# A change to a kernel

A Trainium2 kernel in raw Bass. Each change is traced through the code before it is run; then its result is given, and at the end why.

## The inputs

From the reference program:

~~~python
kernel_name = 'mk_metaformer_d2_conv_nchw256_r4_a414dd'
~~~

The reference program's inputs, by name, type and shape:

~~~text
x: float32 [8, 64, 16, 16]
L0_conv_w_off: float32 [27, 64, 3, 3]
L0_conv_b_off: float32 [27]
L0_conv_w: float32 [64, 64, 3, 3]
L0_conv_b: float32 [64]
L0_conv_gamma: float32 [64]
L0_conv_beta: float32 [64]
L0_conv_run_mean: float32 [64]
L0_conv_run_var: float32 [64]
L0_ffn_U_i: float32 [64, 64]
L0_ffn_V_i: float32 [64, 64]
L0_ffn_b_i: float32 [64]
L0_ffn_U_f: float32 [64, 64]
L0_ffn_V_f: float32 [64, 64]
L0_ffn_b_f: float32 [64]
L0_ffn_U_c: float32 [64, 64]
L0_ffn_V_c: float32 [64, 64]
L0_ffn_b_c: float32 [64]
L0_ffn_U_o: float32 [64, 64]
L0_ffn_V_o: float32 [64, 64]
L0_ffn_b_o: float32 [64]
L1_conv_offset_w: float32 [27, 64, 3, 3]
L1_conv_offset_b: float32 [27]
L1_conv_dcn_w: float32 [64, 64, 3, 3]
L1_ffn_router_w: float32 [8, 64]
L1_ffn_w1: float32 [8, 682, 64]
L1_ffn_w2: float32 [8, 64, 682]
L1_ffn_w3: float32 [8, 682, 64]
~~~

## The kernel

This version passes the check below. Parts that the changes do not touch are left out, as marked.

~~~python
import itertools
import math
from contextlib import ExitStack
import concourse.bass as bass
from concourse import mybir
F32 = mybir.dt.float32
F16 = mybir.dt.float16
I32 = mybir.dt.int32
ALU = mybir.AluOpType
ACT = mybir.ActivationFunctionType
AX = mybir.AxisListType
B, C, H, W = 8, 64, 16, 16
T = H * W
BQ = B // 2
COLS = BQ * T
P = 2 * C
TAPS = 9
OFF = 3 * TAPS
PW = W + 2
PADN = PW * PW
NP = 6
KG = 3
# ... lines 23 to 28 left out
RING = 3
# ... lines 30 to 33 left out
CHUNK = 256
# ... lines 35 to 40 left out
PH = PT * 128
W2B = PT + 1
W13K = 2 * PAIRS * PH // CHUNK
W2K = PAIRS * W2B * C // CHUNK
PAIRK = 2 * PH // CHUNK + W2B * C // CHUNK
# ... lines 46 to 53 stand in the diff
PRE = 3
SLOTS = (3, 4, 5, 7, 9, 10, 11, 12, 13)
MLAG = 3
# ... lines 57 to 60 left out
WTOP = 14
# ... lines 62 to 65 left out
def build(nc, x, consts, conv_w, conv_b, sample_w, bn, lstm_u, lstm_v, lstm_b, router, w13, w2, out):
    with ExitStack() as ctx:
# ... lines 68 to 71 left out
        bank = [ctx.enter_context(nc.psum_tensor(f"bank{i}", [P, 512], F32)) for i in range(8)]
        tent_c = sb("tent_c", [P, 2, 2, TAPS, 16])
        ident = sb("ident", [P, P])
        mean_w = sb("mean_w", [P, P])
        rank_c = sb("rank_c", [P, E])
        xs = sb("xs", [P, COLS])
# ... lines 78 to 80 left out
        pad = [sb(f"pad{p}", [P, PADN]) for p in range(2)]
        convw = [sb(f"convw{l}", [P, 2, NP, OFF]) for l in range(2)]
        convb = sb("convb", [OFF, 2])
        samw = [sb(f"samw{l}", [P, TAPS * C]) for l in range(2)]
        samp = [sb(f"samp{l}", [P, 2, TAPS * C], F16) for l in range(2)]
# ... lines 86 to 88 left out
        om = sb("om", [OFF, T])
        omt = [sb(f"omt{p}", [P, 2, OFF]) for p in range(2)]
# ... lines 91 to 102 left out
        csc = sb("csc", [P, 2, 2])
# ... lines 104 to 120 left out
        wpow = sb("wpow", [1, 3, 2])
# ... lines 122 to 136 left out
        epsc = sb("epsc", [P, 4])
        xrow = spare[:, 0:64].rearrange("p (b t) -> p b t", b=BQ)
        vrow, hrow, yrow = [spare[:, k * 64:k * 64 + 64] for k in range(1, 4)]
# ... lines 140 to 157 left out
        S = {}
        def s(name):
            if name not in S:
                S[name] = sem(name)
            return S[name]
# ... lines 163 to 171 left out
        for n in ("ld_const", "ld_mean", "ld_x", "ld_conv", "ld_lstm", "ld_w13", "ld_late", "ld_w2",
# ... lines 173 to 176 left out
                  "e_pads", "e_conv", "e_om", "e_turn", "e_omt", "e_sig", "e_dist", "e_far", "e_tents", "e_tent",
# ... lines 178 to 183 left out
        def early(m):
            if m < 3:
                return sq[:, m * 288:m * 288 + 288].rearrange("p (k n) -> p k n", n=16)
# ... lines 187 to 200 stand in the diff
                return 2 - m
            return 2 * m + t
        def made(l, m, t, k):
            return KG * products(l, m, t) + k + 1
        block = ctx.enter_context(nc.Block())
        @block.sync
        def _(sp):
            for hf in range(2):
                sp.dma_start(xs[hf * C:hf * C + C, :].rearrange("c (b t) -> c b t", b=BQ), x[hf])\
                    .then_inc(s("ld_x"), 16)
            sp.dma_start(convw[0][:, :, :, :], conv_w[0]).then_inc(s("ld_conv"), 16)
            sp.dma_start(convb[:, :], conv_b).then_inc(s("ld_conv"), 16)
            sp.dma_start(samw[0][:, :], sample_w[0]).then_inc(s("ld_conv"), 16)
# ... lines 214 to 217 left out
            sp.dma_start(convw[1][:, :, :, :], conv_w[1]).then_inc(s("ld_conv"), 16)
            sp.dma_start(samw[1][:, :], sample_w[1]).then_inc(s("ld_late"), 16)
# ... lines 220 to 251 left out
        def _(pe):
            def norm(l, ready, middle=None, end=None):
# ... lines 254 to 258 left out
                for j in range(8):
                    if j % 4 == 0:
                        pe.wait_ge(s(f"n{l}_sq"), j // 4 + 1)
                    mm = nc.tensor.matmul(bank[2][:, 2 * j:2 * j + 2], sq[:, j * 128:j * 128 + 128],
                                          mean_w[:, 0:P:C], start=(j == 0), stop=True, skip_group_check=True)
                mm.then_inc(s(f"n{l}_var"), 1)
# ... lines 265 to 267 left out
                for j in range(8):
                    mm = nc.tensor.transpose(bank[j // 4][:, j % 4 * 128:j % 4 * 128 + 128],
                                             sq[:, j * 128:j * 128 + 128], ident[:, :])
                    if j % 4 == 3:
                        mm.then_inc(s(f"n{l}_rt"), 1)
                if end:
                    end()
            def conv(l):
                c = f"c{l}_"
                def offsets(m, half):
# ... lines 278 to 288 left out
                    if half == 1:
                        mm.then_inc(s(c + "conv_done"), 1)
                def turn_offsets(m):
                    pe.wait_ge(s(c + "om_sb"), m + 1)
                    for t in range(l, 2):
                        mm = nc.tensor.transpose(bank[0][:, 256 + t * OFF:256 + (t + 1) * OFF],
                                                 om[:, t * 128:t * 128 + 128], ident[0:OFF, 0:OFF])
                    mm.then_inc(s(c + "omt_ps"), 1)
                def taps(m, half):
# ... lines 298 to 301 left out
                    src = flat[p][:, half * 128:half * 128 + 128]
                    for j, k0, k1 in ((0, 0, TL), (1, TL, TAPS)):
                        for part in range(2):
                            mm = nc.tensor.matmul(bank[1 + j][:, 0:(k1 - k0) * C], src,
                                                  samp[l][:, part, k0 * C:k1 * C],
                                                  start=(part == 0), stop=(part == 1))
                        mm.then_inc(s(c + "z_ps"), 1)
                def turn_weights(m, g):
                    last = TG * g + TG - 1
                    pe.wait_ge(s(c + "st_ready"), made(l, m, last // 18, last % 18 // (2 * KG)))
                    if NG * m + g >= RING:
                        pe.wait_ge(s(c + "s_low"), NG * m + g - RING + 1)
                    for k in range(TG):
                        t, tap, half = (TG * g + k) // 18, (TG * g + k) % 18 // 2, k % 2
                        mm = nc.tensor.transpose(bank[3 + g % RING][:, k * 128:k * 128 + 128],
                                                 st[m % 2][:, t, tap, half * 128:half * 128 + 128], ident[:, :])
                    mm.then_inc(s(c + "tr_done"), 1)
                def sums(m, h):
# ... lines 320 to 325 left out
                    for k in range(TG):
                        a = TG * h + k
                        t, tap, half = a // 18, a % 18 // 2, k % 2
                        lo = (2 * p + t) * 2 * C
                        for part in (shi, slo):
                            mm = nc.tensor.matmul(bank[6][:, lo:lo + 2 * C], part[:, place(p, h), k, :],
# ... lines 332 to 334 left out
                    mm.then_inc(s(c + "sz_done"), 1)
                def turn(i):
# ... lines 337 to 339 left out
                    for t in range(2):
                        for k in range(2):
                            mm = nc.tensor.matmul(bank[7][:, t * 128:t * 128 + 128],
                                                  osb[:, t, k, :, :].rearrange("p h c -> p (h c)"), ident[:, :],
                                                  start=(t == 0 and k == 0), stop=(k == 1), skip_group_check=True)
                    mm.then_inc(s(c + "out_ps"), 1)
                def last_row():
                    turn_weights(0, 0)
                    row_mean(LAST)
                    turn_weights(0, 1)
                    row_variance(LAST)
                    turn_weights(0, 2)
                if l == 1:
                    last_row()
                    pe.wait_ge(s(f"n{2 * l}_xn"), H)
# ... lines 355 to 361 stand in the diff
                turn_offsets(1)
                taps(0, 1)
                for m in range(B):
                    for g in range(NG):
                        if m + 2 < B:
                            if g < 2:
                                offsets(m + 2, g)
                            elif g == 3:
                                turn_offsets(m + 2)
                        if g == 4 and m + 1 < B:
# ... lines 372 to 400 left out
            def gates_x(r, k):
                q = r % 2
                gate, part = k // 3, k % 3
                lo = (C, 0, 2 * C)[gate]
                bk, col = (bank[5 + q], 0) if gate == 2 else (bank[3 + q], gate * 128)
# ... lines 406 to 408 left out
                else:
                    hf = part - 1
                    rhs = xn[:, :].rearrange("p (b t) -> p b t", b=BQ)[:, :, r * W:r * W + W]
                    nc.tensor.matmul(bk[0:C, col + hf * C:col + hf * C + C], lu[:, hf, lo:lo + C], rhs,
                                     start=False, stop=False, skip_group_check=True)
            def biases():
                pe.wait_ge(s("ld_lstm"), 16 * 3)
                pe.wait_ge(s("l_init"), 3)
                pe.wait_ge(s("l_scaled"), 4)
                for gate in range(3):
# ... lines 419 to 450 stand in the diff
            def spread_scales():
                pe.wait_ge(s("w_pow"), 3)
                nc.tensor.matmul(bank[1][:, 256:258], ones[:, :], wpow[:, 2, :], start=True, stop=True)\
# ... lines 454 to 457 left out
            for n in range(STEPS):
                r, t = n // W, n % W
                pe.wait_ge(s("l_h"), n + 1)
                prev = hr[:, (n - 1) % (2 * W), :]
                both = bank[3 + r % 2][0:C, 0:256].rearrange("p (k b t) -> p k t b", k=2, t=W)
                go = bank[5 + r % 2][0:C, 0:128].rearrange("p (b t) -> p t b", t=W)[:, t, :]
                nc.tensor.matmul(both[:, 0, t, :], lv[:, C:2 * C], prev, start=False, stop=True,
                                 skip_group_check=True)
                nc.tensor.matmul(both[:, 1, t, :], lv[:, 0:C], prev, start=False, stop=True,
# ... lines 467 to 472 stand in the diff
                    spread_scales()
                if t in SLOTS and r + 1 < H:
                    gates_x(r + 1, SLOTS.index(t))
                if r > 0 and t == 6:
# ... lines 477 to 486 stand in the diff
            for j in range(8):
                if j % 4 == 0:
                    pe.wait_ge(s("n3_xn"), j // 4 + 1)
                mm = nc.tensor.matmul(bank[6][:, j * 16:j * 16 + 16], xn[:, j * 128:j * 128 + 128], rw[:, :],
                                      start=(j == 0), stop=True, skip_group_check=True)
            mm.then_inc(s("m_log"), 1)
            pe.wait_ge(s("m_parts"), 2)
            U = 2 * NCH * PT
            with pe.Fori(0, PAIRS // 2) as i:
                def first(u):
# ... lines 497 to 501 left out
                    for k in range(2):
                        col = k * PH + k0
# ... lines 504 to 507 left out
                def second(u):
# ... lines 509 to 514 left out
                    for j in range(JJ):
                        lo = j % 2 * 4 * C + k * 2 * C
                        for part in (hh, hl):
                            mm = nc.tensor.matmul(bank[4 + 2 * (g % 2) + j // 2][:, lo:lo + n],
# ... lines 519 to 521 left out
                    if t == PT - 1:
                        mm.then_inc(s("m_y"), 1)
# ... lines 524 to 528 left out
            for j in range(8):
                if j % 4 == 0:
                    pe.wait_ge(s("m_sum"), j // 4 + 1)
                mm = nc.tensor.transpose(bank[6 + j // 4][:, j % 4 * 128:j % 4 * 128 + 128],
                                         sq[:, j * 128:j * 128 + 128], ident[:, :])
                if j % 4 == 3:
                    mm.then_inc(s("m_tr"), 1)
        @block.scalar
        def _(act):
            act.dma_start(mean_w[:, :], consts[:, 0:P]).then_inc(s("ld_mean"), 16)
            act.dma_start(ident[:, :], consts[:, P:2 * P]).then_inc(s("ld_mean"), 16)
            def norm(l, eps, following):
                nc.scalar.preload_act_table(ACT.Sqrt)
                for j in range(2):
                    col = slice(j * 512, j * 512 + 512)
                    act.wait_ge(s(f"n{l}_xc"), j + 1)
                    nc.scalar.activation(sq[:, col], xc[:, col], ACT.Square).then_inc(s(f"n{l}_sq"), 1)
# ... lines 546 to 549 left out
            def conv(l):
                c = f"c{l}_"
                def pads(m):
# ... lines 553 to 557 left out
                    src = pixels(xc if l else xn, own, own + C, b4).rearrange("c (y x) -> c y x", x=W)
                    for lo, x0 in ((own, 1), (other, 0)):
                        dst = pad[p][lo:lo + C, :].rearrange("c (y x) -> c y x", x=PW)
                        nc.scalar.copy(dst[:, 1 + y0:1 + H, x0:x0 + W], src[:, y0:H, :]).then_inc(s(c + "pads"), 1)
                def offsets(m):
                    act.wait_ge(s(c + "conv_done"), m + 1)
                    nc.scalar.activation(om[:, l * 128:T], bank[0][0:OFF, l * 128:T], ACT.Identity,
                                         bias=convb[:, l:l + 1]).then_inc(s(c + "om_sb"), 1)
                def turned(m):
# ... lines 567 to 570 left out
                    nc.scalar.copy(omt[p][:, l:2, :].rearrange("p t k -> p (t k)"),
                                   bank[0][:, 256 + l * OFF:256 + 2 * OFF]).then_inc(s(c + "omt_sb"), 1)
# ... lines 573 to 579 left out
                def tents(m):
# ... lines 581 to 583 left out
                    if m > 1:
                        act.wait_ge(s(c + "st_ready"), made(l, m - 2, 1, KG - 1))
                    nc.scalar.activation(tent[m % 2][:, l:2, :, :], far[:, l:2, :, :], ACT.Relu, scale=-1.0,
                                         bias=epsc[:, 2:3]).then_inc(s(c + "tents"), 1)
                def taps(m, half):
# ... lines 589 to 600 left out
                def summed(i):
# ... lines 602 to 604 left out
                    for p in range(2):
                        ins = nc.scalar.copy(osb[:, :, :, p, :],
                                             bank[6][:, p * 256:p * 256 + 256]
                                             .rearrange("p (t k c) -> p t k c", t=2, k=2))
                    ins.then_inc(s(c + "osb"), 1)
                def result(i):
# ... lines 611 to 613 left out
                    if l == 0:
                        nc.scalar.activation(ores[:, :], bank[7][:, 0:T], ACT.Relu, scale=bnw[:, 0:1],
                                             bias=bnw[:, 4:5]).then_inc(s(c + "out_sb"), 1)
                    else:
                        nc.scalar.activation(ores[:, :], bank[7][:, 0:T], ACT.Copy, scale=csc[:, 1, 1:2])\
                            .then_inc(s(c + "out_sb"), 1)
                if l == 0:
                    act.wait_ge(s("n0_xn"), 2)
                else:
                    high(0, 0)
# ... lines 624 to 630 stand in the diff
                    act.wait_ge(s("e_conv"), B)
                    act.wait_ge(s("n2_xn"), H)
                pads(0)
# ... lines 634 to 637 left out
                taps(0, 0)
# ... lines 639 to 670 left out
            nc.scalar.activation(bnw[:, 0:1], bnp[:, 3:4], ACT.Sqrt, bias=epsc[:, 1:2]).then_inc(s("bn_a"), 1)
# ... lines 672 to 676 left out
            def high_part(k):
                e, c = (2, 3, 0, 1)[k // PAIRK], k % PAIRK
                q = e % 2
                if k == 0:
                    act.wait_ge(s("w_scale"), 2)
                if k == 2 * PAIRK:
                    act.wait_ge(s("w_stored"), 96)
                if c < 2 * PH // CHUNK:
                    col = slice(c * CHUNK, c * CHUNK + CHUNK)
                    nc.scalar.activation(wh[q][:, col], w13s[:, e, col], ACT.Copy, scale=wsc[:, 0:1])\
                        .then_inc(s("w_high"), 1)
                else:
                    a = (c - 2 * PH // CHUNK) * (CHUNK // C)
                    row = slice(a, a + CHUNK // C)
                    nc.scalar.activation(w2p[q][:, row, 0, :], w2f[:, e, row, :], ACT.Copy, scale=wsc[:, 1:2])\
                        .then_inc(s("w_high"), 1)
            def lift(r, hf):
                if r >= 2:
                    act.wait_ge(s("l_res"), r - 1)
                nc.scalar.activation(hup[C * hf:C * hf + C, r % 2, :, :],
                                     hr[:, r % 2 * W:r % 2 * W + W, BQ * hf:BQ * hf + BQ].rearrange("p t b -> p b t"),
                                     ACT.Copy, scale=0.5).then_inc(s("l_up"), 1)
            def row_square(r):
                act.wait_ge(s("n2_xc"), r + 1)
                nc.scalar.activation(hrow[:, :], xrow[:, :, :].rearrange("p b t -> p (b t)"), ACT.Square)\
                    .then_inc(s("n2_sq"), 1)
            def row_seed(r):
# ... lines 704 to 735 stand in the diff
            act.wait_ge(s("l_zero"), 1)
            for n in range(STEPS):
                r, t = n // W, n % W
                both = bank[3 + r % 2][0:C, 0:256].rearrange("p (k b t) -> p k t b", k=2, t=W)[:, :, t, :]
                go = bank[5 + r % 2][0:C, 0:128].rearrange("p (b t) -> p t b", t=W)[:, t, :]
# ... lines 741 to 746 left out
                if r > 0 and 1 <= t <= 2:
                    lift(r - 1, t - 1)
                if r > 0 and t == 7:
# ... lines 750 to 763 stand in the diff
            act.wait_ge(s("l_h"), STEPS + 1)
            for hf in range(2):
                lift(H - 1, hf)
            nc.scalar.preload_act_table(ACT.Sqrt)
# ... lines 768 to 779 left out
            with act.Fori(0, PAIRS // 2) as i:
                def high(u):
                    act.wait_ge(s("m_hid"), U * i + u + 3)
                    nc.scalar.copy(hh[:, u % MR, :], hid[:, u % MR, :]).then_inc(s("m_hh"), 1)
# ... lines 784 to 791 left out
        def _(gp):
            for p in range(2):
                nc.gpsimd.memset(pad[p][:, :], 0.0).then_inc(s("zero"), 1)
            nc.gpsimd.memset(epsc[:, 0:1], 1e-6).then_inc(s("zero"), 1)
            nc.gpsimd.memset(epsc[:, 1:2], 1e-5).then_inc(s("zero"), 1)
            nc.gpsimd.memset(epsc[:, 2:3], 1.0).then_inc(s("zero"), 1)
            nc.gpsimd.memset(epsc[:, 3:4], SEED_BIAS).then_inc(s("zero"), 1)
            def conv(l):
# ... lines 800 to 817 left out
                def add(i):
# ... lines 819 to 832 left out
            gp.wait_ge(s("c1_out_ps"), BQ)
# ... lines 834 to 852 left out
        def _(dve):
# ... lines 854 to 873 left out
            def conv(l):
# ... lines 875 to 887 left out
                def tap_images(m, half):
                    for j, k0, k1 in ((0, 0, TL), (1, TL, TAPS)):
                        dve.wait_ge(s(c + "z_act"), 4 * m + 2 * half + j + 1)
                        nc.vector.scalar_tensor_tensor(
# ... lines 892 to 894 left out
                            op0=ALU.mult, op1=ALU.subtract).then_inc(s(c + "z_dve"), 1)
                def distances(m):
# ... lines 897 to 900 left out
                    nc.vector.tensor_tensor(dist[:, l:2, :, :],
                                            tent_c[:, l:2, :, :, :].rearrange("p t a k n -> p t (a k) n"),
                                            shift, ALU.add).then_inc(s(c + "dist"), 1)
                def weighted(m):
# ... lines 905 to 911 left out
                    else:
                        nc.vector.scalar_tensor_tensor(out=tentx[p][:, 1, :, :],
                                                       in0=sig[p][:, 1, :].unsqueeze(2).broadcast_to([P, TAPS, 16]),
                                                       scalar=1.0, in1=tent[p][:, 1, TAPS:2 * TAPS, :],
                                                       op0=ALU.add, op1=ALU.mult).then_inc(s(c + "tent"), 1)
                def low(m, g):
                    dve.wait_ge(s(c + "s_high"), NG * m + g + 1)
                    nc.vector.scalar_tensor_tensor(out=slo[:, place(m % 2, g), :, :].rearrange("p k n -> p (k n)"),
                                                   in0=bank[3 + g % RING][:, :], scalar=SSCALE / (1 + l),
                                                   in1=shi[:, place(m % 2, g), :, :].rearrange("p k n -> p (k n)"),
                                                   op0=ALU.mult, op1=ALU.subtract).then_inc(s(c + "s_low"), 1)
# ... lines 923 to 926 left out
                else:
# ... lines 928 to 930 left out
                    nc.vector.reciprocal(yrow[:, :], yrow[:, :]).then_inc(s("r_newton"), 1)
# ... lines 932 to 943 left out
                for m in range(B):
                    for g in range(NG):
# ... lines 946 to 951 left out
                        if g == 4 and m + 1 < B:
                            tap_images(m + 1, 0)
                        if g == 8 and m + 2 < B:
                            weighted(m + 2)
                        if g == 8 and m + 1 < B:
                            tap_images(m + 1, 1)
            def largest():
                dve.wait_ge(s("ld_conv"), 80)
                dve.wait_ge(s("ld_late"), 32)
# ... lines 961 to 976 stand in the diff
            nc.vector.memset(kept, 0.0).then_inc(s("l_init"), 1)
            nc.vector.memset(hr[:, 2 * W - 1, :], 0.0).then_inc(s("l_h"), 1)
            norm(0, largest, lambda: power("c", cpow, bank[3], KTOP))
            dve.wait_ge(s("c_bc"), 1)
            nc.vector.reciprocal(csc[:, :, 0], bank[3][:, 256:258]).then_inc(s("c_scale"), 1)
            nc.vector.tensor_scalar(csc[:, :, 1], bank[3][:, 256:258], 2.0 ** (KTOP - ZTOP) / SSCALE, None,
                                    ALU.mult).then_inc(s("c_scale"), 1)
            def split_taps(l):
                dve.wait_ge(s("c_scale"), 2)
                nc.vector.tensor_scalar(samp[l][:, 0, :], samw[l][:, :], csc[:, l, 0:1], None, ALU.mult)\
                    .then_inc(s(f"c{l}_taps"), 1)
                dve.wait_ge(s(f"c{l}_taps"), 1)
# ... lines 989 to 994 stand in the diff
            nc.vector.tensor_tensor(bnw[:, 2:3], bnw[:, 1:2], bnp[:, 0:1], ALU.mult).then_inc(s("bn_d"), 1)
            nc.vector.tensor_tensor(bnw[:, 3:4], bnp[:, 4:5], bnp[:, 2:3], ALU.subtract).then_inc(s("bn_d"), 1)
# ... lines 997 to 999 left out
            nc.vector.tensor_tensor(bnw[:, 4:5], bnw[:, 5:6], bnp[:, 1:2], ALU.add).then_inc(s("bn_d"), 1)
            dve.wait_ge(s("c_scale"), 2)
            nc.vector.tensor_tensor(bnw[:, 0:1], bnw[:, 2:3], csc[:, 0, 1:2], ALU.mult).then_inc(s("bn_d"), 1)
# ... lines 1003 to 1007 left out
            def largest_part(k):
# ... lines 1009 to 1016 left out
                nc.vector.tensor_reduce(wpart[:, k:k + 1], part, AX.X, ALU.max, apply_absolute_value=True)\
                    .then_inc(s("w_part"), 1)
            def scales(k):
                if k < 2:
# ... lines 1021 to 1032 stand in the diff
                    nc.vector.tensor_scalar(wsc[:, 4:5], wsc[:, 2:3], 1 / XSCALE, None, ALU.mult)\
                        .then_inc(s("w_fac"), 1)
                elif k == 12:
                    nc.vector.tensor_scalar(wsc[:, 5:6], wsc[:, 0:1], HSCALE / XSCALE / 4.0 ** WTOP, None, ALU.mult)\
                        .then_inc(s("w_fac"), 1)
                elif k == 13:
                    nc.vector.scalar_tensor_tensor(out=wsc[:, 6:7], in0=wsc[:, 2:3], scalar=4.0 ** WTOP / HSCALE,
# ... lines 1040 to 1044 left out
            def low_part(k):
# ... lines 1046 to 1048 left out
                if c < 2 * PH // CHUNK:
                    col = slice(c * CHUNK, c * CHUNK + CHUNK)
                    nc.vector.scalar_tensor_tensor(out=wl[q][:, col], in0=w13s[:, e, col], scalar=wsc[:, 0:1],
                                                   in1=wh[q][:, col], op0=ALU.mult, op1=ALU.subtract)
                else:
                    a = (c - 2 * PH // CHUNK) * (CHUNK // C)
                    row = slice(a, a + CHUNK // C)
                    ins = nc.vector.scalar_tensor_tensor(out=w2p[q][:, row, 1, :], in0=w2f[:, e, row, :],
                                                         scalar=wsc[:, 1:2], in1=w2p[q][:, row, 0, :],
                                                         op0=ALU.mult, op1=ALU.subtract)
                    if c == PAIRK - 1 and k < 2 * PAIRK:
                        ins.then_inc(s("w_split"), 1)
                    elif c == PAIRK - 1:
                        ins.then_inc(s(f"m_w{q}"), 48)
            xsv = xs[:, :].rearrange("p (b t) -> p b t", b=BQ)
            def residual(r):
                dve.wait_ge(s("l_up"), 2 * (r + 1))
                row = slice(r * W, r * W + W)
                nc.vector.tensor_tensor(xsv[:, :, row], xsv[:, :, row], hup[:, r % 2, :, :], ALU.add)\
                    .then_inc(s("l_res"), 1)
# ... lines 1069 to 1079 stand in the diff
                    dve.wait_ge(s("r_seed"), r + 1)
                else:
                    dve.wait_ge(s("r_newton"), 9 * r + k)
                if k % 3 == 0:
                    ins = nc.vector.tensor_tensor(hrow[:, :], yrow[:, :], yrow[:, :], ALU.mult)
                elif k % 3 == 1:
                    ins = nc.vector.tensor_tensor(hrow[:, :], hrow[:, :], vrow[:, :], ALU.mult)
                else:
                    ins = nc.vector.scalar_tensor_tensor(out=yrow[:, :], in0=hrow[:, :], scalar=1.5, in1=yrow[:, :],
                                                         op0=ALU.subtract, op1=ALU.mult)
                ins.then_inc(s("r_newton"), 1)
            def row_result(r, sign):
                dve.wait_ge(s("r_newton"), 9 * r + (9 if r < LAST else 1))
                nc.vector.scalar_tensor_tensor(out=row(xc, r), in0=xrow[:, :, :], scalar=sign,
                                               in1=yrow[:, :].rearrange("p (b t) -> p b t", b=BQ),
                                               op0=ALU.mult, op1=ALU.mult).then_inc(s("n2_xn"), 1)
            def early_distances(m):
                dve.wait_ge(s("e_omt"), m + 1)
                if m > 0:
                    dve.wait_ge(s("e_far"), m)
                shift = omt[m % 2][:, 0, 0:2 * TAPS].unsqueeze(2).broadcast_to([P, 2 * TAPS, 16])
                nc.vector.tensor_tensor(dist[:, 0, :, :], tent_c[:, 0, :, :, :].rearrange("p a k n -> p (a k) n"),
                                        shift, ALU.add).then_inc(s("e_dist"), 1)
            def early_weighted(m):
                dve.wait_ge(s("e_sig"), m + 1)
                dve.wait_ge(s("e_tents"), m + 1)
                nc.vector.scalar_tensor_tensor(out=early(m)[:, TAPS:2 * TAPS, :],
                                               in0=sig[m % 2][:, 0, :].unsqueeze(2).broadcast_to([P, TAPS, 16]),
                                               scalar=1.0, in1=early(m)[:, TAPS:2 * TAPS, :],
                                               op0=ALU.add, op1=ALU.mult).then_inc(s("e_tent"), 1)
            dve.wait_ge(s("l_init"), 3)
            for n in range(STEPS):
                r, t = n // W, n % W
                if n > 0:
                    dve.wait_ge(s("l_hc"), n)
# ... lines 1115 to 1120 stand in the diff
                                               op0=ALU.add, op1=ALU.mult).then_inc(s("l_h"), 1)
                if n < STEPS - 1:
                    dve.wait_ge(s("l_h"), n + 2)
# ... lines 1124 to 1152 stand in the diff
                    scales(n - POWER)
                for part in range(2):
                    if SPLIT[part] < n <= SPLIT[part] + 2 * PAIRK:
                        low_part(2 * PAIRK * part + n - 1 - SPLIT[part])
            residual(H - 1)
# ... lines 1158 to 1161 left out
            def col(k):
# ... lines 1163 to 1167 left out
            def note(ins):
                sm[0] += 1
                ins.then_inc(s("m_sm"), 1)
# ... lines 1171 to 1174 left out
            nc.vector.reduce_max(red[0], logits, AX.X).then_inc(s("m_max"), 1)
            dve.wait_ge(s("m_max"), 1)
            nc.vector.tensor_tensor(col(1), logits, wide(red[0]), ALU.subtract).then_inc(s("m_max"), 1)
# ... lines 1178 to 1204 left out
            with dve.Fori(0, PAIRS // 2) as i:
                def gather(g, n):
# ... lines 1207 to 1209 left out
                    for jj in range(n % 2 * 2, n % 2 * 2 + 2):
                        j, hf = g % 2 * JJ + jj, g // 2 % 2
                        mm = nc.vector.scalar_tensor_tensor(
# ... lines 1213 to 1216 left out
                    if n % 2 == 1:
                        mm.then_inc(s("m_acc"), 1)
# ... lines 1219 to 1235 left out
            for q in range(2):
                half = slice(8 * q, 8 * q + 8)
                nc.vector.tensor_tensor(sq[:, q * 512:q * 512 + 512].rearrange("p (g c) -> p g c", c=C),
                                        parts[:, half, 0, :], parts[:, half, 1, :], ALU.add).then_inc(s("m_sum"), 1)
            for q in range(2):
                dve.wait_ge(s("m_tr"), q + 1)
                nc.vector.tensor_tensor(xs[:, q * 512:q * 512 + 512], xs[:, q * 512:q * 512 + 512],
                                        bank[6 + q][:, :], ALU.add).then_inc(s("m_out"), 1)
# ... lines 1244 to 1265 left out
        side = np.stack([t for ky in range(3) for t in (w[:, :, ky, 1], zero)], 0)
# ... lines 1267 to 1309 left out
~~~

## The check

Each version is built for the chip and then run in the instruction-level simulator with its race detector on. The run must end, and the outputs must be finite and agree with the reference within bounds. A version can fail by a data race, a semaphore race, a deadlock, NaN or inf, wrong values, a read of memory that it has not written, or a refusal by the build. The simulator fills memory that was never written with NaN and refuses most reads of bytes that still belong to an earlier tile. The race detector takes semaphore waits and drains, with what follows from them, as order. Queue order serves between TensorE's matmuls and transposes, except in the row-tile case below; on another engine it does not order a compute instruction's write after an earlier compute instruction's read, whatever the distance. It also counts as data races, when nothing orders them, two engines on one PSUM bank and 32-partition quadrant, reads included; two matmuls from different row tiles of one tiling mode into one bank and quadrant; and two Pool instructions in which different Q7 cores both read or both write the same 16 partitions, the cores being counted from each operand's start partition. A wait on an engine's compute instruction covers its earlier compute instructions. Most reads of SBUF or PSUM bytes last written under another tensor's name are refused, padding included.

## Change 1, to the kernel above

~~~diff
--- before.py
+++ after.py
@@ -46,8 +46,7 @@
 MAX0 = 4
 POWER = MAX0 + W13K + W2K
 SPLIT = (POWER + 16, POWER + 30 + 2 * PAIRK)
-EARLY = 164
-STRIDE = 11
+FIRST = 160
 LAST = H - 1
 SEED_SCALE = -0.5 * math.log(2.0) / 2.0 ** 23
 SEED_BIAS = 0.5 * math.log(2.0) * (126.0 - 0.043)
@@ -187,14 +186,16 @@
             return held[:, m - 3, :, :]
         def row(t, r):
             return t[:, :].rearrange("p (b t) -> p b t", b=BQ)[:, :, r * W:r * W + W]
-        def image_step(n, k):
-            m = (n - EARLY - k) // STRIDE
-            return m if (n - EARLY - k) % STRIDE == 0 and 0 <= m < B else None
-        def offset_step(n):
-            for k in range(NP):
-                m = image_step(n, 2 + k)
+        def image_step(n, upper, lower):
+            for p, k in ((0, upper), (1, lower)):
+                if (n - FIRST - k) % W == 0 and 0 <= (n - FIRST - k) // W < BQ:
+                    return 2 * ((n - FIRST - k) // W) + p
+            return None
+        def thirds(n):
+            for k in range(2):
+                m = image_step(n, 14 + k, 17 + k)
                 if m is not None:
-                    return m, k
+                    return m, KG * k
             return None
         def products(l, m, t):
             if l == 1 and m + t == 1 and m < 2:
@@ -355,7 +356,7 @@
                 offsets(0, 0)
                 offsets(0, 1)
                 turn_offsets(0)
-                pe.wait_ge(s(c + "taps"), 2)
+                pe.wait_ge(s(c + "taps"), 2 + 2 * l)
                 taps(0, 0)
                 offsets(1, 0)
                 offsets(1, 1)
@@ -419,32 +420,45 @@
                     gates_x(0, 3 * gate)
             def row_mean(r):
                 pe.wait_ge(s("l_res"), r + 1)
-                nc.tensor.matmul(bank[2][:, 0:BQ * W], mean_w[:, :], row(xs, r), start=True, stop=True)\
+                if turned_images(r) > 0:
+                    pe.wait_ge(s("e_omt"), turned_images(r))
+                if r + 1 == POWER // W + 1:
+                    pe.wait_ge(s("w_scale"), 2)
+                nc.tensor.matmul(bank[1][:, 0:BQ * W], mean_w[:, :], row(xs, r), start=True, stop=True)\
                     .then_inc(s("n2_mean"), 1)
+            def turned_images(r):
+                return min(B, max(0, 2 * (r + 1 - FIRST // W)))
             def row_variance(r):
                 pe.wait_ge(s("n2_sq"), r + 1)
-                nc.tensor.matmul(bank[2][:, BQ * W:2 * BQ * W], mean_w[:, :], hrow[:, :], start=True, stop=True)\
+                nc.tensor.matmul(bank[1][:, BQ * W:2 * BQ * W], mean_w[:, :], hrow[:, :], start=True, stop=True)\
                     .then_inc(s("n2_var"), 1)
-            def early_offsets(m, j):
+            def early_offsets(m, k):
                 p = m % 2
-                if j == 0:
+                if k == 0:
                     pe.wait_ge(s("e_pads"), 2 * m + 2)
+                    pe.wait_ge(s("r_half"), FIRST // W + m // 2)
                     if m > 0:
+                        pe.wait_ge(s("e_om"), m)
+                    if p == 0 and m > 0:
                         pe.wait_ge(s("e_omt"), m)
                 img = pad[p][:, :].rearrange("p (y x) -> p y x", x=PW)
-                ky, kx = j // 2, 2 * (j % 2)
-                mm = nc.tensor.matmul(bank[1][0:OFF, 0:128], convw[1][:, p, j, :], img[:, ky:ky + 8, kx:kx + W],
-                                      start=(j == 0), stop=(j == NP - 1))
-                if j == NP - 1:
+                for j in range(k, k + KG):
+                    ky, kx = j // 2, 2 * (j % 2)
+                    mm = nc.tensor.matmul(bank[1][0:OFF, 256:384], convw[1][:, p, j, :], img[:, ky:ky + 8, kx:kx + W],
+                                          start=(j == 0), stop=(j == NP - 1))
+                if k + KG == NP:
                     mm.then_inc(s("e_conv"), 1)
             def early_turn(m):
                 pe.wait_ge(s("e_om"), m + 1)
-                nc.tensor.transpose(bank[1][:, 128:128 + OFF], om[:, 0:128], ident[0:OFF, 0:OFF])\
-                    .then_inc(s("e_turn"), 1)
+                if m > 0:
+                    pe.wait_ge(s("e_omt"), m)
+                nc.tensor.transpose(bank[1][:, 384 + m % 2 * OFF:384 + (m % 2 + 1) * OFF], om[:, 0:128],
+                                    ident[0:OFF, 0:OFF]).then_inc(s("e_turn"), 1)
             norm(1, [("c0_res", BQ)], biases)
             pe.wait_ge(s("n1_xn"), 2)
             def largest_weights():
                 pe.wait_ge(s("w_max"), 2)
+                pe.wait_ge(s("r_half"), POWER // W)
                 for k in range(2):
                     nc.tensor.transpose(bank[1][0:1, k * 128:k * 128 + 128], wmax[:, k:k + 1], ident[:, :])\
                         .then_inc(s("w_tr"), 1)
@@ -467,6 +481,8 @@
                                  skip_group_check=True).then_inc(s("l_gi"), 1)
                 nc.tensor.matmul(go, lv[:, 2 * C:3 * C], prev, start=False, stop=True,
                                  skip_group_check=True).then_inc(s("l_o"), 1)
+                if image_step(n, 17, 20) is not None:
+                    early_turn(image_step(n, 17, 20))
                 if n == POWER + 2:
                     largest_weights()
                 elif n == POWER + 7:
@@ -477,10 +493,8 @@
                     row_mean(r - 1)
                 elif r > 0 and t == 8:
                     row_variance(r - 1)
-                if offset_step(n):
-                    early_offsets(*offset_step(n))
-                if image_step(n, 9) is not None:
-                    early_turn(image_step(n, 9))
+                if thirds(n):
+                    early_offsets(*thirds(n))
             pe.wait_ge(s("ld_late"), 32)
             conv(1)
             norm(3, [("c1_res", BQ)])
@@ -624,7 +638,7 @@
                     row_square(LAST)
                     high(0, 1)
                     act.wait_ge(s("n2_var"), H)
-                    nc.scalar.activation(yrow[:, :], bank[2][:, BQ * W:2 * BQ * W], ACT.Sqrt, bias=epsc[:, 0:1])\
+                    nc.scalar.activation(yrow[:, :], bank[1][:, BQ * W:2 * BQ * W], ACT.Sqrt, bias=epsc[:, 0:1])\
                         .then_inc(s("n2_sd"), 1)
                     nc.scalar.preload_act_table(ACT.Tanh)
                     high(0, 2)
@@ -704,32 +718,33 @@
                 act.wait_ge(s("r_half"), r + 1)
                 nc.scalar.activation(yrow[:, :], vrow[:, :].bitcast(I32), ACT.Exp, scale=SEED_SCALE,
                                      bias=epsc[:, 3:4]).then_inc(s("r_seed"), 1)
-            def early_pads(m):
+            def early_pads(m, side):
                 p, b4 = m % 2, m // 2
                 own, other = C * p, C * (1 - p)
                 act.wait_ge(s("n2_xn"), 9)
                 if m > 1:
                     act.wait_ge(s("e_conv"), m - 1)
                 src = pixels(xc, own, own + C, b4).rearrange("c (y x) -> c y x", x=W)
-                for lo, x0 in ((own, 1), (other, 0)):
-                    dst = pad[p][lo:lo + C, :].rearrange("c (y x) -> c y x", x=PW)
-                    nc.scalar.copy(dst[:, 1:10, x0:x0 + W], src[:, 0:9, :]).then_inc(s("e_pads"), 1)
+                lo, x0 = ((own, 1), (other, 0))[side]
+                dst = pad[p][lo:lo + C, :].rearrange("c (y x) -> c y x", x=PW)
+                nc.scalar.copy(dst[:, 1:10, x0:x0 + W], src[:, 0:9, :]).then_inc(s("e_pads"), 1)
             def early_offsets(m):
                 act.wait_ge(s("e_conv"), m + 1)
-                nc.scalar.activation(om[:, 0:128], bank[1][0:OFF, 0:128], ACT.Identity, bias=convb[:, 1:2])\
+                nc.scalar.activation(om[:, 0:128], bank[1][0:OFF, 256:384], ACT.Identity, bias=convb[:, 1:2])\
                     .then_inc(s("e_om"), 1)
             def early_turned(m):
                 p = m % 2
                 if m > 1:
                     act.wait_ge(s("e_tent"), m - 1)
                 act.wait_ge(s("e_turn"), m + 1)
-                nc.scalar.copy(omt[p][:, 0, :], bank[1][:, 128:128 + OFF]).then_inc(s("e_omt"), 1)
+                nc.scalar.copy(omt[p][:, 0, :], bank[1][:, 384 + p * OFF:384 + (p + 1) * OFF]).then_inc(s("e_omt"), 1)
                 act.wait_ge(s("e_omt"), m + 1)
                 nc.scalar.activation(sig[p][:, 0, :], omt[p][:, 0, 2 * TAPS:OFF], ACT.Tanh, scale=0.5)\
                     .then_inc(s("e_sig"), 1)
-            def early_tents(m):
+            def early_far(m):
                 act.wait_ge(s("e_dist"), m + 1)
                 nc.scalar.activation(far[:, 0, :, :], dist[:, 0, :, :], ACT.Abs).then_inc(s("e_far"), 1)
+            def early_tents(m):
                 act.wait_ge(s("e_far"), m + 1)
                 nc.scalar.activation(early(m), far[:, 0, :, :], ACT.Relu, scale=-1.0, bias=epsc[:, 2:3])\
                     .then_inc(s("e_tents"), 1)
@@ -750,14 +765,17 @@
                     row_square(r - 1)
                 elif r > 0 and t == 9:
                     row_seed(r - 1)
-                if image_step(n, 0) is not None:
-                    early_pads(image_step(n, 0))
-                if image_step(n, 8) is not None:
-                    early_offsets(image_step(n, 8))
-                if image_step(n, 10) is not None:
-                    early_turned(image_step(n, 10))
-                if image_step(n, 12) is not None:
-                    early_tents(image_step(n, 12))
+                for side in range(2):
+                    if image_step(n, 10 + side, 12 + side) is not None:
+                        early_pads(image_step(n, 10 + side, 12 + side), side)
+                if image_step(n, 16, 19) is not None:
+                    early_offsets(image_step(n, 16, 19))
+                if image_step(n, 17, 20) is not None:
+                    early_turned(image_step(n, 17, 20))
+                if image_step(n, 21, 23) is not None:
+                    early_tents(image_step(n, 21, 23))
+                if image_step(n, 20, 22) is not None:
+                    early_far(image_step(n, 20, 22))
                 for part in range(2):
                     if SPLIT[part] <= n < SPLIT[part] + 2 * PAIRK:
                         high_part(2 * PAIRK * part + n - SPLIT[part])
@@ -961,16 +979,20 @@
                 for l in range(2):
                     nc.vector.tensor_reduce(cmax[:, l:l + 1], samw[l][:, :], AX.X,
                                             ALU.max, apply_absolute_value=True).then_inc(s("c_max"), 1)
-            def power(name, pw, src, top):
-                dve.wait_ge(s(f"{name}_tr"), 2)
-                nc.vector.reduce_max(pw[:, 0, :], src[0:1, 0:256].rearrange("p (k n) -> p k n", k=2), AX.X)\
-                    .then_inc(s(f"{name}_pow"), 1)
-                dve.wait_ge(s(f"{name}_pow"), 1)
-                nc.vector.tensor_scalar(pw[:, 1, :], pw[:, 0, :], 2.0 ** -100, 2.0 ** -top, ALU.max, ALU.mult)\
-                    .then_inc(s(f"{name}_pow"), 1)
-                dve.wait_ge(s(f"{name}_pow"), 2)
-                nc.vector.tensor_scalar(pw[:, 2, :].bitcast(I32), pw[:, 1, :].bitcast(I32), 0x7F800000, None,
-                                        ALU.bitwise_and).then_inc(s(f"{name}_pow"), 1)
+            def power(name, pw, src, top, steps=(0, 1, 2)):
+                for k in steps:
+                    if k == 0:
+                        dve.wait_ge(s(f"{name}_tr"), 2)
+                        ins = nc.vector.reduce_max(pw[:, 0, :], src[0:1, 0:256].rearrange("p (k n) -> p k n", k=2), AX.X)
+                    elif k == 1:
+                        dve.wait_ge(s(f"{name}_pow"), 1)
+                        ins = nc.vector.tensor_scalar(pw[:, 1, :], pw[:, 0, :], 2.0 ** -100, 2.0 ** -top,
+                                                      ALU.max, ALU.mult)
+                    else:
+                        dve.wait_ge(s(f"{name}_pow"), 2)
+                        ins = nc.vector.tensor_scalar(pw[:, 2, :].bitcast(I32), pw[:, 1, :].bitcast(I32), 0x7F800000,
+                                                      None, ALU.bitwise_and)
+                    ins.then_inc(s(f"{name}_pow"), 1)
             nc.vector.memset(ones[:, :], 1.0).then_inc(s("l_init"), 1)
             nc.vector.memset(scan_add[:, :, :], 1.0).then_inc(s("l_init"), 1)
             dve.wait_ge(s("l_init"), 2)
@@ -989,6 +1011,16 @@
                 nc.vector.scalar_tensor_tensor(out=samp[l][:, 1, :], in0=samw[l][:, :], scalar=csc[:, l, 0:1],
                                                in1=samp[l][:, 0, :], op0=ALU.mult, op1=ALU.subtract)\
                     .then_inc(s(f"c{l}_taps"), 1)
+            def split_part(k):
+                col = slice(k // 2 * 288, k // 2 * 288 + 288)
+                if k % 2 == 0:
+                    nc.vector.tensor_scalar(samp[1][:, 0, col], samw[1][:, col], csc[:, 1, 0:1], None, ALU.mult)\
+                        .then_inc(s("c1_taps"), 1)
+                else:
+                    dve.wait_ge(s("c1_taps"), k)
+                    nc.vector.scalar_tensor_tensor(out=samp[1][:, 1, col], in0=samw[1][:, col], scalar=csc[:, 1, 0:1],
+                                                   in1=samp[1][:, 0, col], op0=ALU.mult, op1=ALU.subtract)\
+                        .then_inc(s("c1_taps"), 1)
             dve.wait_ge(s("bn_a"), 1)
             nc.vector.reciprocal(bnw[:, 1:2], bnw[:, 0:1]).then_inc(s("bn_d"), 1)
             dve.wait_ge(s("bn_d"), 1)
@@ -1021,12 +1053,12 @@
                     dve.wait_ge(s("w_part"), W13K + W2K)
                     part = wpart[:, 0:W13K] if k == 0 else wpart[:, W13K:W13K + W2K]
                     nc.vector.reduce_max(wmax[:, k:k + 1], part, AX.X).then_inc(s("w_max"), 1)
-                elif k == 4:
-                    power("w", wpow, bank[1], WTOP)
-                elif k == 9:
+                elif 4 <= k < 7:
+                    power("w", wpow, bank[1], WTOP, (k - 4,))
+                elif k == 8:
                     dve.wait_ge(s("w_bc"), 1)
                     nc.vector.tensor_copy(wsc[:, 2:4], bank[1][:, 256:258]).then_inc(s("w_scale"), 1)
-                elif k == 10:
+                elif k == 9:
                     nc.vector.reciprocal(wsc[:, 0:2], bank[1][:, 256:258]).then_inc(s("w_scale"), 1)
                 elif k == 11:
                     dve.wait_ge(s("w_scale"), 2)
@@ -1069,11 +1101,11 @@
             def row_centre(r):
                 dve.wait_ge(s("n2_mean"), r + 1)
                 nc.vector.tensor_tensor(xrow[:, :, :], row(xs, r),
-                                        bank[2][:, 0:BQ * W].rearrange("p (b t) -> p b t", b=BQ), ALU.subtract)\
+                                        bank[1][:, 0:BQ * W].rearrange("p (b t) -> p b t", b=BQ), ALU.subtract)\
                     .then_inc(s("n2_xc"), 1)
             def row_half(r):
                 dve.wait_ge(s("n2_var"), r + 1)
-                nc.vector.tensor_scalar(vrow[:, :], bank[2][:, BQ * W:2 * BQ * W], 0.5, 0.5e-6, ALU.mult, ALU.add)\
+                nc.vector.tensor_scalar(vrow[:, :], bank[1][:, BQ * W:2 * BQ * W], 0.5, 0.5e-6, ALU.mult, ALU.add)\
                     .then_inc(s("r_half"), 1)
             def row_newton(r, k):
                 if k == 0:
@@ -1115,6 +1147,20 @@
                 dve.wait_ge(s("l_act"), n + 1)
                 nc.vector.tensor_tensor_scan(cell[:, :, :].rearrange("p b k -> p (b k)"),
                                              gates, scan_add[:, :, :].rearrange("p b k -> p (b k)"), 0.0, ALU.mult, ALU.add).then_inc(s("l_c"), 1)
+                if r > 0 and t == 4:
+                    residual(r - 1)
+                elif r > 0 and t == 7:
+                    row_centre(r - 1)
+                elif r > 0 and t == 9:
+                    row_half(r - 1)
+                elif 0 < r < LAST and t >= 10:
+                    row_newton(r - 1, t - 10)
+                elif r == LAST and 10 <= t < 15:
+                    row_newton(r - 1, 2 * (t - 10))
+                if r > 1 and t < 3:
+                    row_newton(r - 2, 6 + t)
+                elif r > 1 and t == 3:
+                    row_result(r - 2, -1.0)
                 dve.wait_ge(s("l_oact"), n + 1)
                 dve.wait_ge(s("l_tc"), n + 1)
                 nc.vector.scalar_tensor_tensor(out=hr[:, n % (2 * W), :], in0=tog[:, :], scalar=1.0, in1=tcell[:, :],
@@ -1124,29 +1170,16 @@
                     nc.vector.scalar_tensor_tensor(out=kept, in0=hr[:, n % (2 * W), :], scalar=0.5,
                                                    in1=cell[:, :, 2], op0=ALU.mult, op1=ALU.mult)\
                         .then_inc(s("l_hc"), 1)
-                if r > 0 and t == 4:
-                    residual(r - 1)
-                elif r > 0 and t == 6:
-                    row_centre(r - 1)
-                elif r > 0 and t == 8:
-                    row_half(r - 1)
-                elif 0 < r < LAST and t >= 9:
-                    row_newton(r - 1, t - 9)
-                elif r == LAST and 9 <= t < 12:
-                    for k in range(3):
-                        row_newton(r - 1, 3 * (t - 9) + k)
-                elif r == LAST and t == 12:
+                if r == LAST and 10 <= t < 14:
+                    row_newton(r - 1, 2 * (t - 10) + 1)
+                elif r == LAST and t == 14:
                     row_result(r - 1, -1.0)
-                if r > 1 and t < 2:
-                    row_newton(r - 2, 7 + t)
-                elif r > 1 and t == 2:
-                    row_result(r - 2, -1.0)
-                if n == EARLY - 20:
-                    split_taps(1)
-                if image_step(n, 10) is not None:
-                    early_distances(image_step(n, 10))
-                if image_step(n, 13) is not None:
-                    early_weighted(image_step(n, 13))
+                if 148 <= n < 156 and n % 2 == 0:
+                    split_part((n - 148) // 2)
+                if image_step(n, 19, 21) is not None:
+                    early_distances(image_step(n, 19, 21))
+                if image_step(n, 23, 24) is not None:
+                    early_weighted(image_step(n, 23, 24))
                 if MAX0 <= n < POWER:
                     largest_part(n - MAX0)
                 elif POWER <= n < POWER + 15:
~~~

### Trace

**1. The diff, hunk by hunk.**
- Constants: `EARLY` and `STRIDE` give way to `FIRST = 160`.
- `image_step(n, upper, lower)`: image 2q at n = 160+upper+16q, image 2q+1 at 160+lower+16q. `thirds` issues three matmuls per step.
- PE `conv`: the wait on `c1_taps` becomes 4.
- PE `row_mean` and `row_variance` move from `bank[2]` to `bank[1]`, columns 0:64 and 64:128. `row_mean` gains waits on `e_omt` and `w_scale`.
- PE `early_offsets` writes `bank[1][0:27, 256:384]`, `early_turn` writes `bank[1][:, 384+27p:411+27p]`, and `largest_weights` gains an `r_half` wait.
- PE loop: `early_turn` moves ahead of the row work.
- ACT: the last Sqrt reads `bank[1]`, `early_pads` is split by side, and `early_far` is split from `early_tents`.
- DVE: `power` runs by steps, `split_part` is new, `scales` shifts, and the row reads move to `bank[1]`. Row work moves between the scan and the `hr` write, with new t values.

**2. Step table**, n = 160+16q+k, r = 10+q for k < 16.
- Even image: pads 10 and 11, PE offsets 14 and 15, ACT offsets 16, turn and turned 17, distances 19, far 20, tents 21, weighted 23.
- Odd image: pads 12 and 13, PE offsets 17 and 18, ACT offsets 19, turn and turned 20, distances 21, far 22, tents 23, weighted 24.
- For q = 3 the last step is 232, inside the 256 steps of 16 rows by 16.

**3. Deadlock in the recurrence?** PE step n waits `l_h >= n+1`. DVE work now placed before the `hr` write must depend only on PE and ACT work of step n or earlier.
- `residual` at t=4 needs the lifts at t=1 and 2.
- `row_centre` at t=7 needs `row_mean` from PE t=6, which waits `l_res` from t=4.
- ACT `row_square` at t=7 waits `n2_xc`. DVE's centre follows the scan, which needs only `l_act` from another engine. The printed `lift` and `row_square` stand after the left-out lines 741 to 746, so whether `l_tc` is raised first is not printed. In either order the centre does not need `l_tc`.
- `row_variance` at PE t=8 gives `row_half` at DVE t=9, and `row_seed` follows at ACT t=9.
- PE `early_offsets` for m=0 at n=174 waits `r_half >= 10`. `row_half(9)` runs at n=169 as the tenth increment.
- `row_mean(10)` at n=182 waits `e_omt >= turned_images(10) = 2`, given at n=180. `row_mean(9)` needs 0, and `row_mean(13)` at n=230 needs 8, given at n=228.
- `early_turned(2)` at n=193 waits `e_tent >= 1`, given at n=183. For m=3 at n=196 it waits 2, given at n=184.
- `n2_xn >= 9` needs `row_result(8)` at n=163, before the pads at 170.

No cycle appears.

**4. Newton counts.** Row r-1 gets k=0..5 at t=10..15 and k=6..8 at t=0..2 of the next row, then the result at t=3. Row 13 finishes at r=15, t=0..3. Row 14 gets even k=0,2,4,6,8 before `hr` at t=10..14 and odd k=1,3,5,7 after it at t=10..13. The order is 0 to 8, with the result after k=8. The counts `9*r+k` hold.

**5. `hrow`, `xrow`, `vrow` reuse.** `row_square(r)` writes `hrow` after `n2_xc >= r+1`. The centre at t=7 is later on DVE than the Newton steps at t=0..2, so the wait covers them.
- The centre rewrites `xrow` after `row_result` read it at t=3. It waits `n2_mean`, which follows `l_res`, raised by `residual` at t=4, a later DVE instruction.
- `row_half` rewrites `vrow` through the same chain.
- Newton writes of `hrow` follow `r_seed`, `r_half` and `n2_var`, hence PE's read.

Each is ordered.

**6. `bank[1]` in rows 10 to 14.** The Trainium skill, "PSUM — Partial Sum Buffer", states that two engines on one bank and quadrant collide even on disjoint columns, so each neighbour needs an edge.
- `row_half(9)` then PE offsets(0): `r_half >= 10`.
- ACT offsets(0): `e_conv >= 1`. Turn(0): `e_om >= 1`. Turned(0): `e_turn >= 1`.
- PE offsets(1) at n=177, issued after turn(0), waits `e_pads >= 4`, `r_half >= 10` and `e_om >= 1`. The `e_omt` wait stands under `if p == 0 and m > 0`, so m=1 skips it.

**7. Is PE offsets(1) ordered with ACT turned(0)?** Both fall in step 177.
- The copy `nc.scalar.copy(omt[p][:, 0, :], bank[1][:, 384 + p * OFF:...])` reads all 128 partitions. The matmuls write `bank[1][0:OFF, 256:384]`, partitions 0 to 26, so both touch quadrant 0.
- The copy's only PE wait is `e_turn >= 1`, which covers the transpose and earlier PE work, not the later matmuls.
- PE's waits reach ACT only as far as `e_pads` 4 (n=173) and `e_om` 1 (n=176), both before the copy. `l_h >= 178` follows from ACT's recurrence work of step 176, also before it.
- At n=177, t=1 is not in `SLOTS`, so `gates_x` adds no wait, and neither row matmul runs.
- The passing code waited `e_omt >= m` for every m > 0, and that edge is gone for odd m.

The pair is unordered: a PE write and an ACT read on bank 1, quadrant 0. It recurs at n=193, 209 and 225. The matmuls at n=178 follow `l_h >= 179`, which passes through ACT's step 177 recurrence work; that also precedes the copy.

**8. Remaining `bank[1]` edges.**
- Turn(1) waits `e_om >= 2` and `e_omt >= 1`.
- `row_mean(10)` waits `e_omt >= 2`.
- Offsets(2) waits `r_half >= 11`.
- No `start=True` matmul falls inside an open offsets group, because each group runs at t=14,15 or t=1,2, and at t=1 `early_turn` is issued before it.

**9. The weight-scale window.** `PT` and `PAIRS` are defined in left-out lines, so `POWER` cannot be formed.
- `largest_weights` at POWER+2 waits `r_half >= POWER//16`, and `spread_scales` runs at POWER+7.
- Both must fall between `row_half` at t=9 and the next `row_mean` at t=6, which bounds POWER mod 16. The residue is not shown.
- `row_mean` of row POWER//16 waits `w_scale >= 2`, given at POWER+9.
- If the residue were wrong, the wait on `r_half` or on `w_scale` here could not be met, which is a deadlock.

**10. `split_part`.** k=0..3 run at n=148..154 over columns 0:288 and 288:576 of `samp[1]`, which holds 9×64 = 576. The odd parts wait `c1_taps >= k`. Four increments match PE's wait of `2 + 2*l = 4`. The `c_scale` wait is dropped, but DVE already passed `c_scale >= 2` earlier in its queue.

**11. `far` and `dist`.** Far(1) at n=182 rewrites `far` after tents(0) read it at n=181. Far(1) waits `e_dist >= 2`. Distances(1) waited `e_omt >= 2` and `e_far >= 1`, both raised before tents(0). No printed wait names `e_tents` here. DVE's instruction at n=181 follows `l_tc` of step 181, which precedes tents(0) on ACT. ACT's own recurrence waits at n=182 are left out, so this write after read stays open as a second candidate, later than step 7.

**12. Weighing.** No deadlock, count mismatch or illegal operand shows in the printed lines. The missing `e_omt` edge for odd images leaves PE's offset matmuls and ACT's `omt` copy unordered on bank 1, quadrant 0, first at n=177, on every schedule. The `far` hazard and the scale window rank below it, and the `far` hazard is of the same class. The forecast is a data race.

Verdict before the run: it fails with a data race (chance of passing: 6 in 100).

### Result

The version failed with a data race.

~~~text
PsumBankConflict: PSUM bank conflict (core 0): Activation READ(bank1) and the earlier PE WRITE(bank1) both use PSUM bank 1, partitions 0-31, and nothing orders them: the earlier instruction is PE instruction #1722 and engine Activation is only synchronized with PE instructions through #1719.
Prior Instruction I-2340 :  PE Matmult out=[dt.float32@bank1_set+256:[[512, 27], [1, 128]]] in=[dt.float32@pad1_set+18:[[324, 128], [18, 8], [1, 16]], dt.float32@convw1_set+216:[[324, 128], [1, 27]]] start_tensor_calc=False stop_tensor_calc=False tile_size=(128, 32) tile_position=(0, 0) 
Current Instruction I-7237 : ACT TensorCopy wait:S[e_turn]>=1 out=[dt.float32@omt0_set:[[54, 128], [1, 27]]] in=[dt.float32@bank1_set+384:[[512, 128], [1, 27]]]  update:S[e_omt]++1
~~~

## Trying a fix

Step 7 found this fault. PE #1722, reading `pad1_set+18` and `convw1_set+216`, is j = 2 of image 1; Activation, synchronized through #1719, reads `bank1_set+384` into `omt0_set`. The `p == 0` condition set it off. Every image after the first needs `e_omt >= m`.

~~~diff
--- before.py
+++ after.py
@@ -440,5 +440,5 @@
                     if m > 0:
                         pe.wait_ge(s("e_om"), m)
-                    if p == 0 and m > 0:
+                    if m > 0:
                         pe.wait_ge(s("e_omt"), m)
                 img = pad[p][:, :].rearrange("p (y x) -> p y x", x=PW)
~~~

The wait holds the odd image's matmuls until the previous `omt` copy has read bank 1. It cannot deadlock: at n = 177, 193, 209 and 225 `early_turn` is issued earlier in the same PE step, and the copy needs only that and older work. Far(1) over tents(0) is likely ordered by `l_act` and `l_c` of step 182, though the latter wait is in left-out lines. That and the unprinted scale window are the remaining risks. Chance of passing: 88 in 100.

The patched version passed the check.

The pass confirms that the restored `e_omt` wait removes the reported conflict and brings no deadlock; the patched version was not run on a chip. It cures the fault and gives up the freedom of an odd image's matmuls to overlap the previous `omt` copy. The waits on `e_om` in `early_offsets` and on `e_omt` in `early_turn` now add no order. The forecast's order for `far` still rests on left-out lines. No other place needs mending.

## Why change 1 failed

The deciding rule comes from the message and the Trainium skill, "PSUM — Partial Sum Buffer", which agree: two engines on one bank and quadrant collide even on disjoint columns. The original kernel also shared `bank[1]` here, but its first matmul of each later image waited for the previous image's copy. On a chip an overlap would raise a collision error and could corrupt the copy (not run).

The trace in hindsight. Steps 6 and 7 decided it, and both hold. Step 9 rested on the unprinted `POWER`, and steps 3, 7 and 11 on left-out recurrence lines. The patched version keeps the weight-scale waits of step 9 and the `early_far` and `early_tents` code of step 11 unchanged, so the check raises neither doubt there. The wait that orders the `far` rewrite is not printed. The message reports one conflict only, so it does not confirm the repeats at n = 193, 209 and 225.

To carry over. When PE writes and ACT or DVE reads for alternating items are packed into different columns of one PSUM bank and a wait is made conditional on parity, list the accesses that share a step and check that a semaphore orders each pair on the same bank and quadrant.
